# A change to a kernel

A Trainium2 kernel in raw Bass for eight cores. Each change is traced through the code before it is run; then its result is given, and at the end why.

## The inputs

From the reference program:

~~~python
kernel_name = 'mk_xattn_ffn_d4_seqx_r8_328d9b'
~~~

The reference program's inputs, by name, type and shape, before any split over the cores:

~~~text
x: float32 [32, 64, 128]
ctx_1024: float32 [32, 64, 128]
mask_BxS2_if0: int32 [32, 64]
L0_xattn_Wq: float32 [128, 128]
L0_xattn_bq: float32 [128]
L0_xattn_Wk: float32 [128, 128]
L0_xattn_bk: float32 [128]
L0_xattn_Wv: float32 [128, 128]
L0_xattn_bv: float32 [128]
L0_xattn_Wo: float32 [128, 128]
L0_xattn_bo: float32 [128]
L0_ffn_U1: float32 [128, 32]
L0_ffn_V1: float32 [32, 512]
L0_ffn_b1: float32 [512]
L0_ffn_U2: float32 [512, 32]
L0_ffn_V2: float32 [32, 128]
L0_ffn_b2: float32 [128]
L1_xattn_W_ih: float32 [512, 256]
L1_xattn_W_hh: float32 [512, 128]
L1_xattn_b_ih: float32 [512]
L1_xattn_b_hh: float32 [512]
L1_xattn_Wq: float32 [128, 128]
L1_xattn_Wout: float32 [128, 256]
L1_xattn_b_out: float32 [128]
L1_ffn_up: float32 [8, 256, 128]
L1_ffn_gate: float32 [8, 256, 128]
L1_ffn_down: float32 [8, 128, 256]
L1_ffn_router: float32 [8, 128]
L1_ffn_w_up_s: float32 [256, 128]
L1_ffn_w_gate_s: float32 [256, 128]
L1_ffn_w_down_s: float32 [128, 256]
L2_xattn_igate_kernel: float32 [384, 4]
L2_xattn_igate_bias: float32 [4]
L2_xattn_fgate_kernel: float32 [384, 4]
L2_xattn_fgate_bias: float32 [4]
L2_xattn_outnorm_scale: float32 [128]
L2_ffn_w1: float32 [512, 128]
L2_ffn_conv_w: float32 [512, 1, 3]
L2_ffn_conv_b: float32 [512]
L2_ffn_w2: float32 [128, 512]
L3_xattn_Wk: float32 [128, 128]
L3_xattn_bk: float32 [128]
L3_xattn_Wv: float32 [128, 128]
L3_xattn_bv: float32 [128]
L3_xattn_Wq: float32 [128, 128]
L3_xattn_bq: float32 [128]
L3_xattn_Woff: float32 [80, 128]
L3_xattn_boff: float32 [80]
L3_xattn_Wo: float32 [128, 128]
L3_xattn_bo: float32 [128]
L3_ffn_Wr: float32 [128, 8]
L3_ffn_rb: float32 [8]
L3_ffn_W1: float32 [8, 128, 256]
L3_ffn_W2: float32 [8, 256, 128]
L3_ffn_W3: float32 [8, 128, 256]
L3_ffn_Ws1: float32 [128, 256]
L3_ffn_Ws2: float32 [256, 128]
L3_ffn_Ws3: float32 [128, 256]
~~~

## The kernel

This version passes the check below. Parts that the changes do not touch are left out, as marked.

~~~python
import numpy as np
import concourse.bass as bass
import concourse.mybir as mybir
from concourse.bass_utils import run_bass_kernel_spmd
from contextlib import ExitStack
F32 = mybir.dt.float32
BF16 = mybir.dt.bfloat16
I32 = mybir.dt.int32
ALU = mybir.AluOpType
ACT = mybir.ActivationFunctionType
AX = mybir.AxisListType
NCORES = 8
B_ALL, T, D = 32, 64, 128
B = B_ALL // NCORES
TOK = B * T
LN_EPS, HEAD_EPS = 1e-5, 1e-6
GE = "sem-ge"
MAGIC = 1.5 * 2.0 ** 23
BIG = 1e30
SPLIT = T // 2
# ... lines 21 to 23 left out
NB = B * SPLIT
E, HID = 8, 256
KH = HID // 128
FF, RANK = 512, 32
FB = FF // 128
# ... lines 29 to 31 left out
HEADS, HD, NK = 16, 8, 5
HH = HEADS // 2
PTS = HEADS * NK
PAIRS = B // 2
def spread(ap, axis, n):
    shape = list(ap.shape)
    return ap.unsqueeze(axis).broadcast_to(shape[:axis] + [n] + shape[axis:])
def cut(i, n):
    return slice(i * n, i * n + n)
PACKS = {
    "first": [("ident", 128, 128), ("centre", 128, 128), ("mean", 128, 128), ("x", 128, TOK), ("cT", 128, TOK)],
    "attn": [("wq", 128, R * 32), ("wk", 128, R * 32), ("wv", 128, R * 32), ("wo", 128, 4 * 128),
             ("bq", 128, R), ("bk", 128, R), ("bv", 128, R), ("bo", 128, 1)],
    "ffn": [("u1", 128, RANK), ("v1", RANK, FF), ("u2", 128, FB * RANK), ("v2", RANK, D), ("b1", 128, FB), ("b2", 128, 1)],
    "lstm": [("w_x", 128, 512), ("w_a", 128, 512), ("w_h", 128, 512), ("l_wq", 128, 128), ("wout_c", 128, 128),
             ("wout_h", 128, 128), ("b_out", 128, 32), ("b_ih", 128, 512), ("b_hh", 128, 512), ("rowmask", 2, 4 * 32),
             ("colmask", 2, T + 1), ("rowsel", 128, B)],
    "moe1": [("router1", 128, E), ("up1", 128, E * HID), ("gate1", 128, E * HID), ("down1", 128, E * HID),
             ("up1s", 128, HID), ("gate1s", 128, HID), ("down1s", 128, HID), ("rank", 128, E)],
    "mid": [("gw", 128, 3 * 2 * NH), ("gb", 128, 2 * NH), ("scale", 128, 1), ("headmean", 128, 128), ("headcentre", 128, 128),
            ("heads", 128, NH), ("tri", 128, 128), ("causal", 128, 128), ("pick128", NH, NH * 128), ("pick32", NH, 128),
# ... lines 53 to 60 stand in the diff
PIECES = {"mid": 4, "moe1": 8, "moe2": 8}
PICK_PARTS = 3
def build(nc, w, mask, out):
    ctx = ExitStack()
    with ctx:
        def sb(name, shape, dt=F32):
            return ctx.enter_context(nc.sbuf_tensor(name, shape, dt))
        def sem(name):
            return ctx.enter_context(nc.semaphore(name))
        ps = ctx.enter_context(nc.psum_tensor("ps", [128, 8, 512], F32))
        v, loaded = {}, {}
        tiles = {}
        for pack, parts in PACKS.items():
            tiles[pack] = sb("pack_" + pack, [128, sum(c for _, _, c in parts)])
            loaded[pack] = sem("loaded_" + pack)
# ... lines 76 to 80 left out
        mask_loaded = sem("mask_loaded")
        out_stored = sem("out_stored")
# ... lines 83 to 87 left out
        cT = v["cT"]
        ident = v["ident"]
        eps_ln, eps_head = sb("eps_ln", [128, 1]), sb("eps_head", [128, 1])
        consts_ready = sem("consts_ready")
        x_done = sem("x_done")
# ... lines 93 to 95 left out
        v_step, p_step = sem("v_step"), sem("p_step")
        counts = {"v": 0, "p": 0}
        def begin(ins):
            counts["v"] += 1
            ins.then_inc(v_step, 1)
        def end(ins):
            return ins.wait_op(v_step, counts["v"], GE)
        def step(ins):
            begin(end(ins))
        def pstep(pool, ins):
            counts["p"] += 1
            ins.then_inc(p_step, 1)
            pool.wait_ge(p_step, counts["p"])
        LNB = 3
        ln_q, ln_r = sb("ln_q", [128, TOK]), sb("ln_r", [128, TOK])
        ln_centred, ln_squared, ln_var, ln_std, ln_done = [sem("ln_" + s) for s in ("centred", "squared", "var", "std", "done")]
        def ln_index(c, which):
            return 5 + 5 * c + which
        def ln_tensor(pe, h, n, src, cols, centre="centre", mean="mean", alone=False):
            nc.tensor.matmul(ps[:, LNB, 0:cols], v[centre], src, start=True, stop=True).then_inc(ln_centred, 1)
# ... lines 116 to 118 left out
            nc.tensor.matmul(ps[:, LNB, 256:256 + cols], v[mean], ln_q[:, 0:cols], start=True, stop=True).wait_op(ln_squared, n + 1, GE).then_inc(ln_var, 1)
# ... lines 120 to 138 left out
        HAT = NK * HH * T
        shared = sb("shared", [128, 3 * HAT])
# ... lines 141 to 253 left out
        def a1_values(dve, h):
            if h >= 1:
                dve.wait_ge(a1_attended, h)
            for r in range(2):
                half = slice(64 * r, 64 * r + 64)
# ... lines 259 to 264 left out
        def a1_add(dve, part):
# ... lines 266 to 269 left out
            for j in range(B):
                ins = nc.vector.scalar_tensor_tensor(xs[:, j], y[:, j], v["bo"], xs[:, j], ALU.add, ALU.add)
# ... lines 272 to 329 left out
        def f2_scalar(act, at, part):
# ... lines 331 to 334 left out
            for k in range(FB):
                nc.scalar.activation(f2_h[:, k, 0:n], ps[:, 3 + k, 0:n], ACT.Gelu_apprx_tanh,
                                     bias=v["b1"][:, k:k + 1]).wait_op(f2_h_ready, FB * part + k + 1, GE).then_inc(f2_gelu_ready, 1)
# ... lines 338 to 436 left out
        GATES, SC = (0, 1), 2
# ... lines 438 to 463 left out
        L_TOTAL, FILL, FILL_BEFORE, FILL_AFTER = 72, 384, 4, 5
        def l_gpsimd(pool):
# ... lines 466 to 479 left out
            for k in range(3):
# ... lines 481 to 483 left out
                ins = nc.gpsimd.memset(l_ones16[row, :], 1.0)
# ... lines 485 to 489 left out
        def l_pre_tensor(pe):
            have(pe, "lstm")
            nc.tensor.matmul(ps[:, SC, 0:TOK], v["l_wq"], cT, start=True, stop=True).then_inc(l_pre_ready, 1)
            for k in range(2):
                for b in range(B):
                    keys = cT[:, T * b + 32 * k:T * b + 32 * k + 32]
# ... lines 496 to 512 left out
        total = ps[:, SC, L_TOTAL:L_TOTAL + 1]
# ... lines 514 to 522 left out
        def l_fill(count):
            for _ in range(count):
                nc.tensor.matmul(ps[:, SC, 128:128 + FILL], l_fill16[:, 0:128], l_fill16[:, 0:FILL], start=True, stop=True)
# ... lines 526 to 604 left out
        mx_ident = sb("mx_ident", [128, 128], BF16)
# ... lines 606 to 617 left out
        def mx_picks_gpsimd(pool):
# ... lines 619 to 621 left out
            rows = PICK_PARTS * E
# ... lines 623 to 633 left out
        def mx_tensor(pe, h, c, second):
# ... lines 635 to 647 left out
            def weight(kind, e, k):
# ... lines 649 to 651 left out
            def turn():
# ... lines 653 to 708 left out
        def mx_vector(dve, h, c, second, route):
# ... lines 710 to 726 left out
            def product(i):
                if i >= 2:
                    dve.wait_ge(mx_down, 9 * n + i - 1)
                th = mx_th[i % 2][:, 0:KH * cols]
                nc.vector.scalar_tensor_tensor(th, th, 1.0, ps[:, GATE_BANK[i % 2], 0:KH * cols], ALU.add,
                                               ALU.mult).wait_op(mx_tanh_ready, 9 * n + i + 1, GE).then_inc(mx_product, 1)
                dve.wait_ge(mx_product, 9 * n + i + 1)
                nc.vector.tensor_tensor(mx_hid[i % 2][:, 0:KH * cols], th, ps[:, up_bank[i % ahead], 0:KH * cols], ALU.mult).wait_op(mx_up_ready, 9 * n + i + 1, GE).then_inc(mx_hid_ready, 1)
# ... lines 735 to 760 left out
        def mx_scalar(act, h, c, second):
# ... lines 762 to 764 left out
            for i in range(len(ITEMS)):
# ... lines 766 to 768 left out
                nc.scalar.activation(mx_th[i % 2][:, 0:KH * cols], ps[:, GATE_BANK[i % 2], 0:KH * cols], ACT.Tanh,
                                     scale=0.5).wait_op(mx_gate_ready, 9 * n + i + 1, GE).then_inc(mx_tanh_ready, 1)
# ... lines 771 to 785 left out
        def m8_route(h, dve, logits, tiles_, size, n):
# ... lines 787 to 807 left out
            for part in range(PICK_PARTS):
                mine = mx_wtok[0:size, 0:tiles_, cut(part, E)]
                ins = nc.vector.tensor_copy(mine, here(m_w))
# ... lines 811 to 896 left out
        def l5_vector(dve, h0, c):
# ... lines 898 to 915 left out
            for i in range(PAIRS):
                e = l5_e[i][:, :, 0:nq]
                yield h0 + 4 + i
                begin(nc.vector.tensor_tensor(e, ps[:, 6 + i, 0:NH * nq].rearrange("p (h s) -> p h s", h=NH), spread(l5_g[:, i, :], 2, nq), ALU.add).wait_op(l5_mb, 2 * c + i + 1, GE))
                end(nc.vector.tensor_tensor(e.rearrange("p h (b t) -> p h b t", b=2), e.rearrange("p h (b t) -> p h b t", b=2), spread(causal, 1, NH), ALU.min)).then_inc(l5_log, 1)
# ... lines 921 to 932 left out
            end(nc.vector.tensor_tensor(l5_h[:, 0:cols], ps[:, 6, 0:cols], n, ALU.mult)).then_inc(l5_h_ready, 1)
        def l5_scalar(act, h0, c):
# ... lines 935 to 940 left out
            nc.scalar.activation(fa, f, ACT.Abs).wait_op(l5_gcopied, c + 1, GE).then_inc(l5_abs, 1)
            nc.scalar.activation(fa, fa, ACT.Exp, scale=-1.0).wait_op(l5_abs, 3 * c + 1, GE).then_inc(l5_abs, 1)
            nc.scalar.activation(fa, fa, ACT.Ln, bias=1.0).wait_op(l5_abs, 3 * c + 2, GE).then_inc(l5_abs, 1)
            for i in range(PAIRS):
                e = l5_e[i][:, :, 0:nq]
                yield h0 + 5 + i
                nc.scalar.activation(e, e, ACT.Exp).wait_op(l5_log, 2 * c + i + 1, GE).then_inc(l5_d, 1)
            nc.scalar.activation(l5_en[:, 0:cols], ps[:, LNB, 0:cols], ACT.Exp, scale=-1.0).wait_op(l5_fmb, c + 1, GE).then_inc(l5_en_ready, 1)
            yield h0 + 7
            nc.scalar.activation(l5_n[:, 0:cols], ps[:, 6, 256:256 + cols], ACT.Abs).wait_op(l5_sums, 2 * c + 2, GE).then_inc(l5_abs_ready, 1)
        hn = sb("hn", [128, PAIRS * QA])
        def l5_add_vector(dve, c):
            a0, a1 = RANGE_A[c]
            xs = x_bt[:, :, a0:a1]
            nc.vector.scalar_tensor_tensor(xs, hn[:, 0:B * (a1 - a0)].rearrange("p (b t) -> p b t", b=B), v["scale"], xs, ALU.mult, ALU.add).wait_op(ln_done, ln_index(c, 2) + 1, GE).then_inc(x_done, 1)
# ... lines 956 to 958 left out
        b6_abs, b6_mean, b6_wscale = [sb("b6_" + k, [128, 2]) for k in ("abs", "mean", "wscale")]
        b6_ones = sb("b6_ones", [128, 128])
# ... lines 961 to 965 left out
        (b6_wstep, b6_wsum, b6_w_ready, b6_padded, b6_x_turned, b6_xq_ready, b6_xq_turned, b6_xqt_ready, b6_up, b6_u_ready, b6_mid, b6_conv, b6_tanh, b6_silu,
         b6_h_turned, b6_hq_ready, b6_hq_turned, b6_hqt_ready, b6_out) = [sem("b6_" + s) for s in (
             "wstep", "wsum", "w_ready", "padded", "x_turned", "xq_ready", "xq_turned", "xqt_ready", "up", "u_ready", "mid", "conv", "tanh", "silu",
             "h_turned", "hq_ready", "hq_turned", "hqt_ready", "out")]
        def b6_setup_gpsimd(pool):
            nc.gpsimd.memset(b6_u[:, :, :, :], 0.0).then_inc(b6_padded, 1)
            nc.gpsimd.memset(b6_ones[:, :], 1.0).then_inc(b6_padded, 1)
        def b6_weight_sums(dve):
            have(dve, "mid")
            for k in range(2):
                nc.vector.tensor_reduce(b6_abs[:, k:k + 1], b6_w[k], AX.X, ALU.add, apply_absolute_value=True).then_inc(b6_wstep, 1)
# ... lines 977 to 983 stand in the diff
            for k in range(2):
                yield at + 1 + 3 * k
                step(nc.vector.tensor_scalar(b6_w[k], b6_w[k], b6_wscale[:, k:k + 1], MAGIC, ALU.mult, ALU.add))
                yield at + 2 + 3 * k
                step(nc.vector.tensor_scalar(b6_w[k], b6_w[k], MAGIC, 1.0, ALU.subtract, ALU.min))
                yield at + 3 + 3 * k
                end(nc.vector.tensor_scalar(b6_w[k], b6_w[k], -1.0, b6_mean[:, k:k + 1], ALU.max, ALU.mult)).then_inc(b6_w_ready, 1)
        def quantise(c, turned, m, dst, src, size, groups, least, back):
            amax, scale, worth = [t[m][0:size, 0:groups] for t in (b6_amax, b6_scale, b6_back)]
            begin(nc.vector.tensor_reduce(amax, src, AX.X, ALU.max, apply_absolute_value=True).wait_op(turned, c + 1, GE))
# ... lines 994 to 997 left out
            for j in range(groups):
                step(nc.vector.tensor_scalar(dst[:, j], src[:, j], scale[:, j:j + 1], MAGIC, ALU.mult, ALU.add))
                ins = nc.vector.tensor_scalar(dst[:, j], dst[:, j], MAGIC, worth[:, j:j + 1], ALU.subtract, ALU.mult)
# ... lines 1001 to 1003 left out
        def b6_tensor(pe, h, c):
# ... lines 1005 to 1007 left out
            pe.wait_ge(ln_done, ln_index(c, 3) + 1)
# ... lines 1009 to 1037 left out
        def b6_vector(dve, h6, c):
# ... lines 1039 to 1044 left out
            for k in range(FB):
# ... lines 1046 to 1048 left out
                begin(nc.vector.scalar_tensor_tensor(y, b6_u[:, k, :, r0:r1], taps[:, k, 0:1], y, ALU.mult, ALU.add).wait_op(b6_mid, FB * c + k + 1, GE))
                end(nc.vector.scalar_tensor_tensor(y, b6_u[:, k, :, r0 + 2:r1 + 2], taps[:, k, 2:3], y, ALU.mult, ALU.add)).then_inc(b6_conv, 1)
# ... lines 1051 to 1057 left out
            nc.vector.tensor_tensor(xs, ps[:, 6, 0:NB].rearrange("p (b t) -> p b t", b=B), xs, ALU.add).wait_op(b6_out, c + 1, GE).then_inc(x_done, 1)
        def b6_scalar(act, h, c):
# ... lines 1060 to 1063 left out
            nc.scalar.copy(b6_xqt[:, 0:cols], ps[:, 5, 0:cols]).wait_op(b6_xq_turned, c + 1, GE).then_inc(b6_xqt_ready, 1)
            yield h + 2
            act.wait_ge(b6_padded, 1)
            for k in range(FB):
                nc.scalar.copy(b6_u[:, k, :, a0 + 1:a1 + 1], ps[:, 6 + k // 2, cut(k % 2, cols)].rearrange("p (b t) -> p b t", b=B)).wait_op(b6_up, FB * c + 2 * (k // 2) + 2, GE).then_inc(b6_u_ready, 1)
            yield h + 3
            for k in range(FB):
                nc.scalar.activation(b6_h[:, k, :].rearrange("p (b t) -> p b t", b=B), b6_u[:, k, :, r0 + 1:r1 + 1], ACT.Identity,
                                     scale=taps[:, k, 1:2], bias=v["cb"][:, k:k + 1]).wait_op(b6_u_ready, FB * c + k + 1, GE).then_inc(b6_mid, 1)
            yield h + 5
# ... lines 1074 to 1295 stand in the diff
        ALL, WIDE, LAST = (0, 1, 2), (0, 2), (2,)
# ... lines 1297 to 1303 stand in the diff
                SLOTS.append(next(s for s in range(SLOTS[-1] + 1, SLOTS[-1] + 4) if s % 3 in thirds))
        def later_tensor(pe, c):
            a0, a1, na = width(c, False)
            r0, r1, _ = width(c, True)
            def norm(stage, which, src, cols, *weights):
# ... lines 1309 to 1313 left out
                yield from ln_tensor(pe, AT[stage], ln_index(c, which), src, cols, *weights)
# ... lines 1315 to 1323 left out
            yield from b6_tensor(pe, AT["ffn6"], c)
# ... lines 1325 to 1355 left out
            yield from d7_tensor(pe, AT["attn7"], c)
        def last_tensor(pe):
            yield AT["norm8"]
            pe.wait_ge(x_done, done(1, 6))
            pe.wait_ge(d7_added, 2)
            yield from ln_tensor(pe, AT["norm8"], LN_MIX8, x, TOK, alone=True)
# ... lines 1362 to 1433 left out
        def _(pool):
            a1_zero_gpsimd(pool)
            l_gpsimd(pool)
            for h in ROUNDS[1]:
                a1_normalise(nc.gpsimd, h)
            b6_setup_gpsimd(pool)
# ... lines 1440 to 1447 stand in the diff
            drain(ln_tensor(pe, 0, 0, x, TOK))
            have(pe, "attn")
            a1_project(pe, A1_ORDER.index(A1_K))
            pe.wait_ge(ln_done, 1)
            a1_project(pe, A1_ORDER.index(A1_Q))
# ... lines 1453 to 1456 left out
            pe.wait_ge(ln_done, 3)
            l_gates_x(0).then_inc(l_gates_ready, 1)
            rest, meanwhile, pending = in_thirds((early_tensor(pe, 1), early_slot), (prepare_tensor(pe), early_slot), (later_tensor(pe, 0), later_slot))
            for t in range(T):
                if t + 1 == RANGE_0[1][0]:
                    pe.wait_ge(ln_done, 5)
# ... lines 1463 to 1468 left out
        def _(dve):
# ... lines 1470 to 1481 left out
            drain(d7_vector(dve, AT["attn7"], 1))
            drain(last_vector(dve))
        @block.scalar
        def _(act):
            act.wait_ge(consts_ready, 2)
            drain(ln_scalar(act, 0, 0, TOK, eps_ln))
# ... lines 1488 to 1493 left out
            drain(d7_scalar(act, AT["attn7"], 1))
            drain(last_scalar(act))
def constants():
    eye = np.eye(128, dtype=np.float32)
    head = np.kron(np.eye(NH, dtype=np.float32), np.ones((DH, DH), np.float32))
    tri = np.kron(np.eye(2, dtype=np.float32), np.triu(np.ones((T, T), np.float32)))
    rowmask = np.ones((2, 4, 32), np.float32)
# ... lines 1501 to 1503 left out
    colmask = np.zeros((2, T + 1), np.float32)
    colmask[0, :T], colmask[1, T] = -BIG, -BIG
    rowsel = np.zeros((128, B), np.float32)
    for j in range(B):
        rowsel[32 * j + j, j] = 1
# ... lines 1509 to 1518 stand in the diff
        "rank": np.tile(np.arange(E, 0, -1, dtype=np.float32), (128, 1)),
        "headmean": head / np.float32(DH), "headcentre": eye - head / np.float32(DH), "heads": head[:, ::DH],
        "tri": tri, "causal": (tri - 1) * np.float32(BIG), "reset": reset,
# ... lines 1522 to 1531 stand in the diff
    rows = lambda n: np.broadcast_to(a[n].reshape(1, -1), (128, a[n].size))
    o = {}
    for k in "qkv":
        wide = np.zeros((128, R, 32), np.float32)
        wide[:, :, :DR] = a["L0_xattn_W" + k].T.reshape(128, R, DR)
        o["w" + k] = wide.reshape(128, -1)
        tall = np.zeros((B, 32, R), np.float32)
        tall[:, :DR] = a["L0_xattn_b" + k].reshape(R, DR).T
        o["b" + k] = tall.reshape(128, R)
    wo = np.zeros((4, 32, 4, 128), np.float32)
# ... lines 1542 to 1567 left out
    o["router2"], o["rb"] = a["L3_ffn_Wr"], rows("L3_ffn_rb")
    gate = np.concatenate([a["L2_xattn_igate_kernel"], a["L2_xattn_fgate_kernel"]], 1)
    o["gw"] = gate.reshape(3, 128, 2 * NH).transpose(1, 0, 2).reshape(128, -1)
    o["gb"] = np.concatenate([rows("L2_xattn_igate_bias"), rows("L2_xattn_fgate_bias")], 1)
    o["scale"] = col("L2_xattn_outnorm_scale")
    o["w1"] = a["L2_ffn_w1"].T
    o["w2"] = a["L2_ffn_w2"].T.reshape(FB, 128, 128).transpose(1, 0, 2).reshape(128, -1)
    o["taps"] = a["L2_ffn_conv_w"].reshape(FB, 128, 3).transpose(1, 0, 2).reshape(128, -1)
# ... lines 1576 to 1583 stand in the diff
    at = 0
    for name, rows, columns in parts:
        whole[:rows, at:at + columns] = values[name]
        at += columns
    return whole
def build_program():
# ... lines 1590 to 1592 left out
    out = nc.dram_tensor("out_x", (D, TOK), F32, kind="ExternalOutput").ap()
    build(nc, w, mask, out)
    return nc
def kernel(**inputs):
    a = {n: np.asarray(t) for n, t in inputs.items()}
    shared = constants() | laid_out(a)
    maps = []
    kept = {n: pack(PACKS[n], shared) for n in PACKS if n not in ("first", "mid")}
    for core in range(NCORES):
        mine = slice(B * core, B * core + B)
# ... lines 1603 to 1613 left out
~~~

## The check

Each version is built for the chip and then run in the instruction-level simulator with its race detector on. The run must end, and the outputs must be finite and agree with the reference within bounds. A version can fail by a data race, a semaphore race, a deadlock, NaN or inf, wrong values, a read of memory that it has not written, or a refusal by the build. The simulator fills memory that was never written with NaN and refuses most reads of bytes that still belong to an earlier tile. The race detector takes semaphore waits and drains, with what follows from them, as order. Queue order serves between TensorE's matmuls and transposes, except in the row-tile case below; on another engine it does not order a compute instruction's write after an earlier compute instruction's read, whatever the distance. It also counts as data races, when nothing orders them, two engines on one PSUM bank and 32-partition quadrant, reads included; two matmuls from different row tiles of one tiling mode into one bank and quadrant; and two Pool instructions in which different Q7 cores both read or both write the same 16 partitions, the cores being counted from each operand's start partition. A wait on an engine's compute instruction covers its earlier compute instructions. Most reads of SBUF or PSUM bytes last written under another tensor's name are refused, padding included.

## Change 1, to the kernel above

~~~diff
--- before.py
+++ after.py
@@ -53,8 +53,8 @@
             ("reset", NH, TOK), ("ctok", 128, PAIRS * D),
             ("w1", 128, FF), ("w2", 128, FF), ("taps", 128, FB * 3), ("cb", 128, FB),
             ("k_w", 128, 128), ("v_w", 128, 128), ("q_w", 128, 128), ("off_w", 128, PTS), ("o_w", 128, 128),
-            ("k_b", 128, 1), ("v_b", 128, D), ("q_b", 128, 1), ("o_b", 128, 1), ("off_b", 128, PTS),
-            ("ref", 128, PTS), ("keys", 128, T), ("loc", 128, 2), ("kmask", 128, 4), ("vmask", 128, 2 * 4)],
+            ("k_b", 128, D), ("v_b", 128, D), ("q_b", 128, 1), ("q_row", 128, D), ("o_b", 128, 1), ("off_b", 128, PTS),
+            ("ref", 128, PTS), ("minus_key", 128, 1), ("loc", 128, 2)],
     "moe2": [("router2", 128, E), ("rb", 128, E), ("up2", 128, E * HID), ("gate2", 128, E * HID), ("down2", 128, E * HID),
              ("up2s", 128, HID), ("gate2s", 128, HID), ("down2s", 128, HID)],
 }
@@ -977,7 +977,7 @@
         def b6_weight_means(pe):
             pe.wait_ge(b6_wstep, 2)
             pe.wait_ge(b6_padded, 2)
-            nc.tensor.matmul(ps[:, 7, 500:502], b6_ones[:, :], b6_abs[:, :], start=True, stop=True).wait_op(d7_kt_ready, 1, GE).then_inc(b6_wsum, 1)
+            nc.tensor.matmul(ps[:, 7, 500:502], b6_ones[:, :], b6_abs[:, :], start=True, stop=True).wait_op(d7_kr_ready, 1, GE).then_inc(b6_wsum, 1)
         def b6_weights(dve, at):
             begin(nc.vector.tensor_scalar(b6_mean[:, :], ps[:, 7, 500:502], 1.0 / (D * FF), 1e-5, ALU.mult, ALU.max).wait_op(b6_wsum, 1, GE))
             step(nc.vector.reciprocal(b6_wscale[:, :], b6_mean[:, :]))
@@ -1074,222 +1074,192 @@
             nc.scalar.activation(b6_th[:, :], b6_h[:, :, :].rearrange("p k n -> p (k n)"), ACT.Tanh, scale=0.5).wait_op(b6_conv, FB * (c + 1), GE).then_inc(b6_tanh, 1)
             yield h + 7
             nc.scalar.copy(b6_hqt[:, :], ps[:, 5, :]).wait_op(b6_hq_turned, c + 1, GE).then_inc(b6_hqt_ready, 1)
+        BLOCKS = HH // 2
+        CHUNK = BLOCKS * NB
+        ROWS = PICK_PARTS * NK * HH
         d7_xn = sb("d7_xn", [128, NB])
         d7_q = sb("d7_q", [128, NB])
-        d7_kt = sb("d7_kt", [128, TOK])
-        d7_kb = sb("d7_kb", [128, B, 4, T])
-        d7_vr = sb("d7_vr", [128, B, D])
-        d7_vb = sb("d7_vb", [128, B, 4, 2, 32])
+        d7_qt = sb("d7_qt", [128, D])
+        d7_kr, d7_vr = sb("d7_kr", [128, B, D]), sb("d7_vr", [128, B, D])
+        d7_kvb = sb("d7_kvb", [128, B, HEADS // 2, 2, 2, HD])
+        d7_fold = sb("d7_fold", [ROWS, NK * HH])
+        d7_sel = sb("d7_sel", [ROWS, NK, HH, T], BF16)
+        d7_parts = sb("d7_parts", [128, 2, PICK_PARTS, NK * HH], BF16)
+        d7_ixt = sb("d7_ixt", [ROWS, 2 * NB], BF16)
         d7_maskf = sb("d7_maskf", [128, T])
         d7_len, d7_linv = sb("d7_len", [128, 1]), sb("d7_linv", [128, 1])
+        d7_base = [sb(f"d7_base{k}", [128, PTS]) for k in range(2)]
         d7_ix, d7_y, d7_r = [sb("d7_" + k, [128, PTS]) for k in ("ix", "y", "r")]
-        d7_hat = [shared[:, cut(k, HAT)].rearrange("p (n m) -> p n m", m=T) for k in range(2)]
-        d7_prod = shared[:, cut(2, HAT)].rearrange("p (n m) -> p n m", m=T)
-        d7_at = [sb(f"d7_at{k}", [128, 4 * NB]) for k in range(2)]
-        d7_ctx = sb("d7_ctx", [128, NB])
+        d7_hat = [shared[:, cut(k, CHUNK)] for k in range(2 * NK)]
+        d7_prod = sb("d7_prod", [128, NK * HH * HD])
+        d7_v = [sb(f"d7_v{k}", [128, NK * HH * HD]) for k in range(2)]
+        d7_ctok, d7_ctx = sb("d7_ctok", [128, D]), sb("d7_ctx", [128, NB])
         d7_sc, d7_mx, d7_sum, d7_rcp = [[sb(f"d7_{k}{i}", [128, n]) for i in range(2)] for k, n in (("sc", NK * HH), ("mx", HH), ("sum", HH), ("rcp", HH))]
-        (d7_kv, d7_kt_ready, d7_vr_ready, d7_kb_ready, d7_vb_ready, d7_len_ready, d7_qp, d7_q_ready, d7_off, d7_ix_ready, d7_scored, d7_first_hat, d7_share, d7_abs, d7_hat_ready, d7_prod_ready,
-         d7_shift, d7_exp, d7_att, d7_w, d7_w_last, d7_summed, d7_at_copied, d7_attended, d7_ctx_copied, d7_out) = [sem("d7_" + s) for s in (
-             "kv", "kt_ready", "vr_ready", "kb_ready", "vb_ready", "len_ready", "qp", "q_ready", "off", "ix_ready", "scored", "first_hat", "share", "abs", "hat_ready", "prod_ready",
-             "shift", "exp", "att", "w", "w_last", "summed", "at_copied", "attended", "ctx_copied", "out")]
-        POINTS = [(0, 2), (2, NK)]
-        W_AT = 13
-        D7_MISC, D7_Q, D7_OFF, D7_CTX, D7_OUT = 2, 0, 128, 256, 384
-        d7_added, d7_half = sem("d7_added"), sem("d7_half")
+        (d7_kv, d7_kr_ready, d7_vr_ready, d7_zeroed, d7_table, d7_sel_ready, d7_qp, d7_q_ready, d7_off, d7_parts_ready, d7_turned, d7_ixt_ready, d7_spread, d7_abs, d7_hat_ready,
+         d7_sampled, d7_v_copied, d7_scored, d7_shift, d7_exp, d7_ctx_ready, d7_ctx_turned, d7_ctx_copied, d7_out, d7_added, d7_qt_ready) = [sem("d7_" + s) for s in (
+             "kv", "kr_ready", "vr_ready", "zeroed", "table", "sel_ready", "qp", "q_ready", "off", "parts_ready", "turned", "ixt_ready", "spread", "abs", "hat_ready",
+             "sampled", "v_copied", "scored", "shift", "exp", "ctx_ready", "ctx_turned", "ctx_copied", "out", "added", "qt_ready")]
+        D7_MISC, D7_SAMPLES, D7_OFF, D7_TURN, D7_OUT = 0, 1, NB, 2 * NB, NB
+        SPREAD_BANKS = ((D7_MISC, D7_MISC), (D7_MISC, LNB))
+        SAMPLES = ps[:, D7_SAMPLES:D7_SAMPLES + 2, :].rearrange("p a b -> p (a b)")[:, 0:NK * BLOCKS * 32].rearrange("p (n s d) -> p n s d", s=2, d=HD)
+        def d7_chunk(k, hh):
+            return 4 + k + 6 * hh
         def d7_pre_tensor(pe, at):
-            nc.tensor.matmul(ps[:, 4, 0:TOK], v["k_w"], cT, start=True, stop=True).then_inc(d7_kv, 1)
-            for b in range(B):
-                yield at + 1 + b // 2
-                for dup in range(2):
-                    mm = nc.tensor.matmul(ps[64 * dup:64 * dup + 64, LNB, cut(b, D)], cT[:, cut(b, T)], v["v_w"], start=True, stop=True)
-            mm.then_inc(d7_kv, 1)
+            for bank, weight in ((4, "k_w"), (LNB, "v_w")):
+                for b in range(B):
+                    if bank == LNB:
+                        yield at + 1 + b // 2
+                    for dup in range(2):
+                        mm = nc.tensor.matmul(ps[64 * dup:64 * dup + 64, bank, cut(b, D)], cT[:, cut(b, T)], v[weight], start=True, stop=True)
+                mm.then_inc(d7_kv, 1)
         def d7_pre_vector(dve, at):
-            nc.vector.tensor_scalar(d7_kt[:, :], ps[:, 4, 0:TOK], v["k_b"], None, ALU.add).wait_op(d7_kv, 1, GE).then_inc(d7_kt_ready, 1)
+            nc.vector.tensor_tensor(d7_kr[:, :, :], ps[:, 4, :].rearrange("p (b d) -> p b d", b=B), spread(v["k_b"], 1, B), ALU.add).wait_op(d7_kv, 1, GE).then_inc(d7_kr_ready, 1)
             yield at + 2
             nc.vector.tensor_tensor(d7_vr[:, :, :], ps[:, LNB, :].rearrange("p (b d) -> p b d", b=B), spread(v["v_b"], 1, B), ALU.add).wait_op(d7_kv, 2, GE).then_inc(d7_vr_ready, 1)
             begin(nc.vector.tensor_copy(d7_maskf[:, :], mask_rows[:, :]).wait_op(mask_loaded, 16, GE))
             step(nc.vector.tensor_reduce(d7_len[:, :], d7_maskf[:, :], AX.X, ALU.add))
             step(nc.vector.tensor_scalar(d7_len[:, :], d7_len[:, :], -1.0, float(T - 1), ALU.mult, ALU.add))
             step(nc.vector.reciprocal(d7_linv[:, :], d7_len[:, :]))
+            step(nc.vector.tensor_tensor(d7_base[1][:, :], v["off_b"], v["ref"], ALU.add))
+            step(nc.vector.tensor_scalar(d7_base[0][:, :], d7_base[1][:, :], v["loc"][:, 0:1], None, ALU.add))
+            step(nc.vector.tensor_scalar(d7_base[1][:, :], d7_base[1][:, :], v["loc"][:, 1:2], None, ALU.add))
+        D7_TABLE = 2 * 2
         def d7_setup_gpsimd(pool):
-            pool.wait_ge(d7_kt_ready, 1)
-            for b in range(B):
-                nc.gpsimd.tensor_tensor(d7_kb[:, b], spread(d7_kt[:, cut(b, T)], 1, 4), spread(v["kmask"], 2, T), ALU.mult).then_inc(d7_kb_ready, 1)
-            pool.wait_ge(d7_vr_ready, 1)
-            vmask = v["vmask"].rearrange("p (j h) -> p j h", j=2)
-            for b in range(B):
-                for jj in range(2):
-                    nc.gpsimd.tensor_tensor(d7_vb[:, b, :, jj, :].rearrange("p x (h d) -> p x h d", h=4), d7_vr[:, b, :].rearrange("p (x h d) -> p x h d", x=4, h=4),
-                                            spread(spread(vmask[:, jj, :], 1, 4), 3, HD), ALU.mult).then_inc(d7_vb_ready, 1)
+            pstep(pool, nc.gpsimd.tensor_copy(d7_fold[:, :], ident[0:ROWS, cut(0, NK * HH)]))
+            for part in range(1, PICK_PARTS):
+                pstep(pool, nc.gpsimd.tensor_tensor(d7_fold[:, :], d7_fold[:, :], ident[0:ROWS, cut(part, NK * HH)], ALU.add))
+            for k in range(NK):
+                nc.gpsimd.tensor_copy(d7_sel[:, k, :, :], spread(d7_fold[:, k:NK * HH:NK], 2, T)).then_inc(d7_sel_ready, 1)
+            nc.gpsimd.memset(d7_kvb[:, :, :, :, :, :], 0.0).then_inc(d7_zeroed, 1)
+            pool.wait_ge(d7_zeroed, 1)
+            for s, (rows, ready) in enumerate(((d7_kr, d7_kr_ready), (d7_vr, d7_vr_ready))):
+                pool.wait_ge(ready, 1)
+                for g in range(2):
+                    half = slice(T * g, T * g + T)
+                    nc.gpsimd.tensor_scalar(d7_kvb[half, :, :, g, s, :], rows[half].rearrange("p b (x g d) -> p b x g d", g=2, d=HD)[:, :, :, g, :],
+                                            -0.5, None, ALU.mult).then_inc(d7_table, 1)
         def d7_tensor(pe, h, c):
             if c == 0:
                 pe.wait_ge(l_y_ready, T)
-            nc.tensor.matmul(ps[:, D7_MISC, D7_Q:D7_Q + NB], v["q_w"], d7_xn[:, :], start=True, stop=True).wait_op(ln_done, ln_index(c, 4) + 1, GE).then_inc(d7_qp, 1)
+            else:
+                pe.wait_ge(d7_added, 1)
+            nc.tensor.matmul(ps[:, D7_MISC, 0:NB], v["q_w"], d7_xn[:, :], start=True, stop=True).wait_op(ln_done, ln_index(c, 4) + 1, GE)
+            nc.tensor.matmul(ps[:, D7_SAMPLES, 0:D], d7_xn[:, :], v["q_w"], start=True, stop=True).then_inc(d7_qp, 1)
             yield h + 1
             nc.tensor.matmul(ps[:, D7_MISC, D7_OFF:D7_OFF + PTS], d7_q[:, :], v["off_w"], start=True, stop=True).wait_op(d7_q_ready, c + 1, GE).then_inc(d7_off, 1)
-            pe.wait_ge(d7_kb_ready, B)
-            for turn in range(B):
-                yield h + 1 + turn
-                if turn == 2:
-                    pe.wait_ge(d7_half, c + 1)
-                for n in range(4):
-                    xx = 2 * (n % 2) + turn // 2
-                    b = (n % 2 + n // 2 + 2 * (turn % 2)) % B
-                    part = slice(32 * xx, 32 * xx + 32)
-                    mm = nc.tensor.matmul(ps[32 * b:32 * b + 32, xx // 2, cut(xx % 2, 4 * T)], d7_q[part, cut(b, SPLIT)],
-                                          d7_kb[part, b, :, :].rearrange("p a b -> p (a b)"), start=True, stop=True)
-                if turn == 1:
-                    mm.then_inc(d7_half, 1)
-            mm.then_inc(d7_scored, 1)
-            pe.wait_ge(d7_vb_ready, 2 * B)
-            def attend(hh):
-                pe.wait_ge(d7_at_copied, 2 * c + hh + 1)
-                for b in range(B):
-                    for jj in range(2):
-                        for y in range(2):
-                            xx = 2 * hh + y
-                            col = NB * (2 * y + jj) + SPLIT * b
-                            mm = nc.tensor.matmul(ps[32 * xx:32 * xx + 32, D7_MISC, D7_CTX + SPLIT * b:D7_CTX + SPLIT * b + SPLIT], d7_vb[:, b, xx, jj, :], d7_at[hh][:, col:col + SPLIT], start=jj == 0, stop=jj == 1)
-                mm.then_inc(d7_attended, 1)
-            if c == 1:
-                pe.wait_ge(d7_att, 2 * c + 1)
-                l_fill(14)
+            yield h + 3
+            pe.wait_ge(d7_parts_ready, c + 1)
             for hh in range(2):
+                mm = nc.tensor.matmul(ps[0:ROWS, D7_MISC, D7_TURN + NB * hh:D7_TURN + NB * hh + NB], d7_parts[:, hh].rearrange("p a b -> p (a b)"), mx_ident[:, :],
+                                      start=True, stop=True)
+            mm.then_inc(d7_turned, 1)
+            def sample(hh, k):
                 u = 2 * c + hh
-                for turn, pr in enumerate((2, 3, 0, 1) if c == hh == 1 else range(4)):
-                    yield h + W_AT + 4 * hh + turn
-                    if pr % 2 == 0:
-                        if c == hh == 1 and pr == 2:
-                            pe.wait_ge(d7_w_last, 1)
-                        else:
-                            pe.wait_ge(d7_w, min(2 * u + pr // 2 + 1, 7))
-                    for k in range(NK):
-                        at = HH * k + 2 * pr
-                        mm = nc.tensor.matmul(ps[:, hh, cut(pr, NB)], d7_hat[hh][:, at:at + 2, :].rearrange("p a b -> p (a b)"), ident, start=k == 0, stop=k == NK - 1)
-                mm.then_inc(d7_summed, 1)
-                if c == 0:
-                    yield h + W_AT + 4 + 4 * hh
-                    attend(hh)
-            if c == 1:
-                attend(0)
-                attend(1)
-            yield h + W_AT + 9
+                if k == 0:
+                    pe.wait_ge(d7_table, D7_TABLE)
+                    pe.wait_ge(d7_qt_ready, c + 1)
+                    if u > 0:
+                        pe.wait_ge(d7_scored, u)
+                        pe.wait_ge(d7_v_copied, u)
+                pe.wait_ge(d7_hat_ready, 5 * u + k + 1)
+                for y in range(BLOCKS):
+                    n = BLOCKS * k + y
+                    for b in range(B):
+                        mm = nc.tensor.matmul(ps[32 * b:32 * b + 32, D7_SAMPLES + n // 16, cut(n % 16, 32)], d7_hat[NK * hh + k][:, NB * y + SPLIT * b:NB * y + SPLIT * b + SPLIT],
+                                              d7_kvb[:, b, BLOCKS * hh + y].rearrange("p g s d -> p (g s d)"), start=True, stop=True)
+                if k == NK - 1:
+                    mm.then_inc(d7_sampled, 1)
+            pe.wait_ge(d7_sel_ready, NK)
+            for hh in range(2):
+                for k in range(NK):
+                    yield h + d7_chunk(k, hh)
+                    n = NK * hh + k
+                    q = 2 * NK * c + n
+                    if n == 0:
+                        pe.wait_ge(d7_ixt_ready, c + 1)
+                    elif c == 0:
+                        pe.wait_ge(d7_abs, q)
+                    elif n >= 2:
+                        pe.wait_ge(d7_abs, q - 1)
+                    for y in range(BLOCKS):
+                        mm = nc.tensor.matmul(ps[:, SPREAD_BANKS[c][n % 2], cut(y, NB)], d7_sel[:, k, 2 * y:2 * y + 2, :].rearrange("p a b -> p (a b)"), d7_ixt[:, cut(hh, NB)],
+                                              start=True, stop=True)
+                    mm.then_inc(d7_spread, 1)
+                    if k > 0:
+                        sample(hh, k - 1)
+                yield h + d7_chunk(NK, hh)
+                sample(hh, NK - 1)
+            yield h + d7_chunk(NK, 1) + 2
+            pe.wait_ge(d7_ctx_ready, 2 * c + 2)
+            nc.tensor.transpose(ps[:, D7_MISC, 0:NB], d7_ctok[:, :], ident).then_inc(d7_ctx_turned, 1)
+            yield h + d7_chunk(NK, 1) + 3
             nc.tensor.matmul(ps[:, D7_MISC, D7_OUT:D7_OUT + NB], v["o_w"], d7_ctx[:, :], start=True, stop=True).wait_op(d7_ctx_copied, c + 1, GE).then_inc(d7_out, 1)
-        def distances(engine, hh, g):
-            first, end = POINTS[g]
-            points = d7_ix[:, NK * HH * hh:NK * HH * hh + NK * HH].rearrange("p (h k) -> p k h", k=NK)[:, first:end, :]
-            return engine.tensor_tensor(d7_hat[hh][:, :, :].rearrange("p (k h) m -> p k h m", k=NK)[:, first:end, :, :], spread(points, 3, T),
-                                        spread(spread(v["keys"], 1, HH), 1, end - first), ALU.subtract)
-        def weigh_points(engine, hh, part):
-            some = slice(HH // 2 * part, HH // 2 * part + HH // 2)
-            hat = d7_hat[hh][:, :, :].rearrange("p (k h) m -> p k h m", k=NK)[:, :, some, :]
-            return engine.tensor_tensor(hat, hat, spread(d7_sc[hh][:, :].rearrange("p (k h) -> p k h", k=NK)[:, :, some], 3, T), ALU.mult)
         def d7_vector(dve, h, c):
             yield h + 1
             ix, y, r = d7_ix[:, :], d7_y[:, :], d7_r[:, :]
             length, inverse = d7_len[:, :], d7_linv[:, :]
-            begin(nc.vector.tensor_tensor(ix, ps[:, D7_MISC, D7_OFF:D7_OFF + PTS], v["off_b"], ALU.add).wait_op(d7_off, c + 1, GE))
-            step(nc.vector.tensor_tensor(ix, ix, v["ref"], ALU.add))
-            step(nc.vector.tensor_scalar(ix, ix, v["loc"][:, c:c + 1], None, ALU.add))
+            nc.vector.tensor_tensor(d7_qt[:, :], ps[:, D7_SAMPLES, 0:D], v["q_row"], ALU.add).wait_op(d7_qp, c + 1, GE).then_inc(d7_qt_ready, 1)
+            begin(nc.vector.tensor_tensor(ix, ps[:, D7_MISC, D7_OFF:D7_OFF + PTS], d7_base[c][:, :], ALU.add).wait_op(d7_off, c + 1, GE))
             step(nc.vector.tensor_scalar(y, ix, inverse, MAGIC, ALU.mult, ALU.add))
             step(nc.vector.tensor_scalar(y, y, MAGIC, length, ALU.subtract, ALU.mult))
             step(nc.vector.tensor_tensor(r, ix, y, ALU.subtract))
             yield h + 2
             step(nc.vector.tensor_scalar(y, r, inverse, 0.0, ALU.mult, ALU.is_lt))
             step(nc.vector.scalar_tensor_tensor(r, y, length, r, ALU.mult, ALU.add))
-            step(nc.vector.tensor_scalar(r, r, 1.0 / (T - 1), 2.0, ALU.mult, ALU.mult))
-            step(nc.vector.tensor_scalar(r, r, -1.0, 1.0, ALU.add, ALU.add))
-            step(nc.vector.tensor_scalar(r, r, float(T), -1.0, ALU.mult, ALU.add))
-            end(nc.vector.tensor_scalar(ix, r, 0.5, None, ALU.mult)).then_inc(d7_ix_ready, 1)
-            dve.wait_ge(d7_ix_ready, c + 1)
-            if c == 1:
-                dve.wait_ge(d7_summed, 1)
-                begin(distances(nc.vector, 0, 0))
-                hat = d7_hat[0][:, HH * POINTS[0][0]:HH * POINTS[0][1], :].rearrange("p a b -> p (a b)")
-                step(nc.vector.scalar_tensor_tensor(hat, hat, -1.0, hat, ALU.mult, ALU.min))
-                end(nc.vector.tensor_scalar(hat, hat, 1.0, 0.0, ALU.add, ALU.max)).then_inc(d7_first_hat, 1)
-            def product(hh, g):
-                q, (first, end) = 4 * c + 2 * hh + g, POINTS[g]
-                some = slice(HH * first, HH * end)
-                if g == 0:
-                    dve.wait_ge(d7_scored, c + 1)
-                ready, count = (d7_first_hat, 1) if q == 4 else (d7_hat_ready, q + 1 - c)
-                nc.vector.tensor_tensor(d7_prod[:, some, :].rearrange("p (k x h) m -> p k x (h m)", k=end - first, x=2),
-                                        d7_hat[hh][:, some, :].rearrange("p (k x h) m -> p k x (h m)", k=end - first, x=2),
-                                        spread(ps[:, hh, :].rearrange("p (x m) -> p x m", x=2), 1, end - first),
-                                        ALU.mult).wait_op(ready, count, GE).then_inc(d7_prod_ready, 1)
-            def total(hh, g):
-                q, (first, end) = 4 * c + 2 * hh + g, POINTS[g]
-                some = slice(HH * first, HH * end)
-                begin(nc.vector.tensor_reduce(d7_sc[hh][:, some], d7_prod[:, some, :], AX.X, ALU.add).wait_op(d7_prod_ready, q + 1, GE))
-            def shift(hh):
+            step(nc.vector.tensor_scalar(ix, r, float(T) / (T - 1), -0.5, ALU.mult, ALU.add))
+            halves = d7_ix[:, :].rearrange("p (a b) -> p a b", a=2)
+            for part in range(PICK_PARTS):
+                mine = d7_parts[:, :, part, :]
+                ins = nc.vector.tensor_copy(mine, halves)
+                if part < PICK_PARTS - 1:
+                    step(ins)
+                    step(nc.vector.tensor_tensor(halves, halves, mine, ALU.subtract))
+            end(ins).then_inc(d7_parts_ready, 1)
+            for hh in range(2):
+                u = 2 * c + hh
+                for k in range(NK):
+                    yield h + d7_chunk(k, hh)
+                    hat = d7_hat[NK * hh + k]
+                    nc.vector.tensor_scalar(hat, hat, -1.0, 0.0, ALU.add, ALU.min).wait_op(d7_abs, NK * u + k + 1, GE).then_inc(d7_hat_ready, 1)
+                yield h + d7_chunk(NK, hh)
+                dve.wait_ge(d7_qt_ready, c + 1)
+                prod = d7_prod[:, :].rearrange("p (k m) -> p k m", k=NK)
                 sc = d7_sc[hh][:, :].rearrange("p (k h) -> p k h", k=NK)
-                step(nc.vector.tensor_reduce(d7_mx[hh][:, :], d7_sc[hh][:, :].rearrange("p (k h) -> p h k", k=NK), AX.X, ALU.max))
+                sc_last = d7_sc[hh][:, :].rearrange("p (k h) -> p h k", k=NK)
+                nc.vector.tensor_tensor(d7_prod[:, :].rearrange("p (k h d) -> p k h d", k=NK, h=HH), SAMPLES[:, :, 0, :].rearrange("p (k h) d -> p k h d", k=NK),
+                                        spread(d7_qt[:, cut(hh, HH * HD)].rearrange("p (h d) -> p h d", h=HH), 1, NK), ALU.mult).wait_op(d7_sampled, u + 1, GE).then_inc(d7_scored, 1)
+                dve.wait_ge(d7_scored, u + 1)
+                begin(nc.vector.tensor_reduce(d7_sc[hh][:, :], d7_prod[:, :].rearrange("p (n d) -> p n d", d=HD), AX.X, ALU.add))
+                step(nc.vector.tensor_reduce(d7_mx[hh][:, :], sc_last, AX.X, ALU.max))
                 end(nc.vector.tensor_tensor(sc, sc, spread(d7_mx[hh][:, :], 1, NK), ALU.subtract)).then_inc(d7_shift, 1)
-            def softmax(hh):
-                u = 2 * c + hh
-                sc = d7_sc[hh][:, :].rearrange("p (k h) -> p k h", k=NK)
-                begin(nc.vector.tensor_reduce(d7_sum[hh][:, :], d7_sc[hh][:, :].rearrange("p (k h) -> p h k", k=NK), AX.X, ALU.add).wait_op(d7_exp, u + 1, GE))
+                yield h + d7_chunk(NK, hh) + 1
+                begin(nc.vector.tensor_reduce(d7_sum[hh][:, :], sc_last, AX.X, ALU.add).wait_op(d7_exp, u + 1, GE))
                 step(nc.vector.reciprocal(d7_rcp[hh][:, :], d7_sum[hh][:, :]))
-                end(nc.vector.scalar_tensor_tensor(sc, sc, 0.5, spread(d7_rcp[hh][:, :], 1, NK), ALU.mult, ALU.mult)).then_inc(d7_att, 1)
-            for hh in range(2):
-                yield h + 7 + 4 * hh
-                product(hh, 0)
-                if c == hh == 1:
-                    softmax(0)
-                yield h + 8 + 4 * hh
-                total(hh, 0)
-                yield h + 9 + 4 * hh
-                product(hh, 1)
-                yield h + 10 + 4 * hh
-                total(hh, 1)
-                shift(hh)
-                yield h + 11 + 4 * hh
-                if c == 0 or hh == 1:
-                    softmax(hh)
-            if c == 1:
-                dve.wait_ge(d7_att, 2 * c + 2)
-                weigh_points(nc.vector, 1, 1).then_inc(d7_w_last, 1)
-            yield h + W_AT + 9
+                step(nc.vector.tensor_tensor(sc, sc, spread(d7_rcp[hh][:, :], 1, NK), ALU.mult))
+                dve.wait_ge(d7_v_copied, u + 1)
+                step(nc.vector.tensor_tensor(d7_prod[:, :].rearrange("p (n d) -> p n d", d=HD), d7_v[hh][:, :].rearrange("p (n d) -> p n d", d=HD), spread(d7_sc[hh][:, :], 2, HD), ALU.mult))
+                end(nc.vector.tensor_reduce(d7_ctok[:, cut(hh, HH * HD)], prod.rearrange("p k m -> p m k"), AX.X, ALU.add)).then_inc(d7_ctx_ready, 1)
+            yield h + d7_chunk(NK, 1) + 4
             dve.wait_ge(d7_out, c + 1)
             r0, r1 = RANGE_B[c]
             xs = x_bt[:, :, r0:r1]
             nc.vector.scalar_tensor_tensor(xs, ps[:, D7_MISC, D7_OUT:D7_OUT + NB].rearrange("p (b t) -> p b t", b=B), v["o_b"], xs, ALU.add, ALU.add).then_inc(d7_added, 1)
         def d7_scalar(act, h, c):
             yield h
-            nc.scalar.activation(d7_q[:, :], ps[:, D7_MISC, D7_Q:D7_Q + NB], ACT.Identity, bias=v["q_b"]).wait_op(d7_qp, c + 1, GE).then_inc(d7_q_ready, 1)
-            for hh in range(2):
-                for g, (first, end) in enumerate(POINTS):
-                    q = 4 * c + 2 * hh + g
-                    buffer = d7_hat[hh][:, HH * first:HH * end, :].rearrange("p a b -> p (a b)")
-                    if q == 4:
-                        continue
-                    yield h + 4 + 4 * hh + 2 * g
-                    act.wait_ge(d7_share, q + 1 - c)
-                    nc.scalar.activation(buffer, buffer, ACT.Abs).then_inc(d7_abs, 1)
-                    yield h + 5 + 4 * hh + 2 * g
-                    nc.scalar.activation(buffer, buffer, ACT.Relu, scale=-1.0, bias=1.0).wait_op(d7_abs, q + 1 - c, GE).then_inc(d7_hat_ready, 1)
-                if hh == 1:
-                    for k in range(2):
-                        yield h + 11 + 4 * k
-                        nc.scalar.activation(d7_sc[k][:, :], d7_sc[k][:, :], ACT.Exp, scale=0.5 * HD ** -0.5).wait_op(d7_shift, 2 * c + k + 1, GE).then_inc(d7_exp, 1)
+            nc.scalar.activation(d7_q[:, :], ps[:, D7_MISC, 0:NB], ACT.Identity, bias=v["q_b"]).wait_op(d7_qp, c + 1, GE).then_inc(d7_q_ready, 1)
+            yield h + 3
+            nc.scalar.copy(d7_ixt[:, :], ps[0:ROWS, D7_MISC, D7_TURN:D7_TURN + 2 * NB]).wait_op(d7_turned, c + 1, GE).then_inc(d7_ixt_ready, 1)
             for hh in range(2):
                 u = 2 * c + hh
-                yield h + W_AT + 3 + 4 * hh
-                nc.scalar.copy(d7_at[hh][:, :], ps[:, hh, :]).wait_op(d7_summed, u + 1, GE).then_inc(d7_at_copied, 1)
-            yield h + W_AT + 8
-            nc.scalar.copy(d7_ctx[:, :], ps[:, D7_MISC, D7_CTX:D7_CTX + NB]).wait_op(d7_attended, 2 * c + 2, GE).then_inc(d7_ctx_copied, 1)
-        def d7_gpsimd(pool, c):
-            pool.wait_ge(d7_ix_ready, c + 1)
-            for hh in range(2):
-                if c == 1:
-                    pool.wait_ge(d7_summed, hh + 1)
-                for g in range(1 if c == 1 and hh == 0 else 0, 2):
-                    distances(nc.gpsimd, hh, g).then_inc(d7_share, 1)
-            for hh in range(2):
-                pool.wait_ge(d7_att, 2 * c + hh + 1)
-                for part in range(1 if c == hh == 1 else 2):
-                    weigh_points(nc.gpsimd, hh, part).then_inc(d7_w, 1)
+                for k in range(NK):
+                    yield h + d7_chunk(k, hh)
+                    n = NK * hh + k
+                    nc.scalar.activation(d7_hat[n], ps[:, SPREAD_BANKS[c][n % 2], :], ACT.Abs, bias=v["minus_key"]).wait_op(d7_spread, 2 * NK * c + n + 1, GE).then_inc(d7_abs, 1)
+                yield h + d7_chunk(NK, hh)
+                nc.scalar.copy(d7_v[hh][:, :].rearrange("p (n d) -> p n d", d=HD), SAMPLES[:, :, 1, :]).wait_op(d7_sampled, u + 1, GE).then_inc(d7_v_copied, 1)
+                nc.scalar.activation(d7_sc[hh][:, :], d7_sc[hh][:, :], ACT.Exp, scale=HD ** -0.5).wait_op(d7_shift, u + 1, GE).then_inc(d7_exp, 1)
+            yield h + d7_chunk(NK, 1) + 2
+            nc.scalar.copy(d7_ctx[:, :], ps[:, D7_MISC, 0:NB]).wait_op(d7_ctx_turned, c + 1, GE).then_inc(d7_ctx_copied, 1)
         def width(c, second):
             r0, r1 = (RANGE_B if second else RANGE_A)[c]
             return r0, r1, B * (r1 - r0)
@@ -1297,7 +1267,7 @@
         NORM, AT = 2, {}
         SLOTS = [0]
         for stage, units, thirds in (("norm4", NORM, ALL), ("mix4", len(ITEMS) + 3, LAST), ("norm5", NORM, ALL), ("lstm5", 8, LAST), ("heads5", NORM, ALL),
-                                     ("norm6", NORM, ALL), ("ffn6", 9, WIDE), ("norm7", NORM, ALL), ("attn7", W_AT + 10, ALL), ("norm8", NORM, ALL),
+                                     ("norm6", NORM, ALL), ("ffn6", 9, WIDE), ("norm7", NORM, ALL), ("attn7", 20, ALL), ("norm8", NORM, ALL),
                                      ("route8", ROUTE, ALL), ("mix8", len(ITEMS) + 2, WIDE)):
             AT[stage] = len(SLOTS)
             for _ in range(units):
@@ -1440,8 +1410,6 @@
             l5_setup_gpsimd(pool)
             mx_picks_gpsimd(pool)
             d7_setup_gpsimd(pool)
-            for c in range(2):
-                d7_gpsimd(pool, c)
         @block.tensor
         def _(pe):
             have(pe, "first")
@@ -1509,10 +1477,6 @@
     reset = np.zeros((NH, TOK), np.float32)
     reset[:, ::T] = -BIG
     time = np.tile(np.arange(SPLIT, dtype=np.float32), B)
-    vmask = np.zeros((128, 2, 4), np.float32)
-    for j in range(2):
-        for dup in range(2):
-            vmask[64 * dup:64 * dup + 64, j, 2 * j + dup] = 1
     return {
         "ident": eye, "centre": eye - np.float32(1 / D), "mean": np.full((128, 128), 1 / D, np.float32),
         "rowmask": rowmask.reshape(2, -1), "colmask": colmask, "rowsel": rowsel,
@@ -1522,10 +1486,8 @@
         "pick128": np.kron(np.eye(NH, dtype=np.float32), np.ones((1, 128), np.float32)),
         "pick32": np.kron(np.eye(NH, dtype=np.float32), np.ones((1, DH), np.float32)),
         "ref": np.tile(np.arange(-NK // 2, NK + -NK // 2, dtype=np.float32), (128, HEADS)),
-        "keys": np.tile(np.arange(T, dtype=np.float32), (128, 1)),
+        "minus_key": -np.tile(np.arange(T, dtype=np.float32), 2)[:, None],
         "loc": np.stack([time, time + SPLIT], 1),
-        "kmask": np.tile(np.kron(np.eye(4, dtype=np.float32), np.ones((HD, 1), np.float32)), (4, 1)),
-        "vmask": vmask.reshape(128, -1),
     }
 def laid_out(a):
     col = lambda n: a[n].reshape(-1, 128).T
@@ -1576,8 +1538,8 @@
     o["cb"] = col("L2_ffn_conv_b")
     for k, n in (("k_w", "Wk"), ("v_w", "Wv"), ("q_w", "Wq"), ("off_w", "Woff"), ("o_w", "Wo")):
         o[k] = a["L3_xattn_" + n].T
-    o["k_b"], o["q_b"], o["o_b"] = col("L3_xattn_bk"), col("L3_xattn_bq"), col("L3_xattn_bo")
-    o["v_b"], o["off_b"] = rows("L3_xattn_bv"), rows("L3_xattn_boff")
+    o["q_b"], o["o_b"] = col("L3_xattn_bq"), col("L3_xattn_bo")
+    o["k_b"], o["v_b"], o["q_row"], o["off_b"] = rows("L3_xattn_bk"), rows("L3_xattn_bv"), rows("L3_xattn_bq"), rows("L3_xattn_boff")
     return o
 def pack(parts, values):
     whole = np.zeros((128, sum(c for _, _, c in parts)), np.float32)
~~~

### Trace

1. Hunks in order.
- PACKS "mid": `k_b` widens from 1 to 128, `q_row` (128) and `minus_key` (1) enter, and `keys`, `kmask`, `vmask` leave. Net +180 columns.
- `b6_weight_means`: the wait moves from `d7_kt_ready` to `d7_kr_ready`.
- The d7 section: new tiles and semaphores, banks 0 (`D7_MISC`), 1 and 2 (`SAMPLES`) and LNB = 3. The sampling moves to TensorE. `d7_gpsimd` goes.
- Slots of "attn7": W_AT + 10 = 23 becomes 20.
- Pool block: the `d7_gpsimd` loop is removed.
- `constants` and `laid_out`: the matching names change.

2. Sizes. B = 4, NB = 128, BLOCKS = 4, CHUNK = 512, ROWS = 3*5*8 = 120. `shared` holds 3*2560 = 7680 columns and the ten hats take 5120. The pack's +180 divides by its 4 pieces. Tiles change by about +18.6 KB against -13.3 KB. The full SBUF total cannot be formed because other allocations are left out. The semaphore tuple has 26 targets and 26 names.

3. Keys and values. `d7_pre_tensor` fills bank 4 and then LNB with 4*128 = 512 columns each, and `mm.then_inc(d7_kv, 1)` fires once per bank. The vector waits for 1 and 2. `spread(v["k_b"], 1, B)` is [128, 4, 128], which matches. The earlier owner of columns 256 to 511 of bank 4 is not shown.

4. Pool setup. `d7_fold` sums three 40-column slices of `ident`, so row r selects column r mod 40, with `pstep` after each write. The slice `k:NK*HH:NK` has 8 elements. `d7_sel_ready` reaches 5, as `pe.wait_ge(d7_sel_ready, NK)` needs. Is the half-partition write a Q7 core race with the memset? The second half starts at 64, so core 0 writes partitions 64 to 79, which core 4 cleared. `pool.wait_ge(d7_zeroed, 1)` stands between them. `d7_table` reaches 4 = D7_TABLE. The memset names five free dims, all contiguous. Whether the builder merges them is not shown.

5. Arithmetic. Before, r/63*2-1+1, times 64, minus 1, halved, gives r*64/63 - 0.5, which the single new line computes. The three bf16 parts restore ix almost to fp32. Rows are part*40 + 5h + k, and `d7_sel[:, k, 2 * y:2 * y + 2, :]` picks heads 2y and 2y+1 on partitions (g, t). `Abs` with `minus_key` gives |ix - t|. The add of -1 and min with 0 give the negative hat, and the table carries -0.5, so each sample has factor +0.5. Exp scale HD**-0.5 and a softmax without 0.5 agree with that. `d7_base[0]` is formed before `d7_base[1]` is overwritten, with a step between.

6. Bank 0. Columns are q 0:128, off 128:208, turn 256:512. PE rewrites bank 0 after `d7_q_ready`, `d7_parts_ready` and `d7_ixt_ready`, which cover its readers. With c = 0, spread n waits `d7_abs` >= n, so the read of n-1 is over. With c = 1, banks alternate 0 and 3; n = 2 waits 11 and n = 9 waits 18, each the end of the read two back. The transpose at the end follows `d7_ctx_ready`, and the output matmul follows `d7_ctx_copied`. For c = 1 the first matmul waits `d7_added` 1. This bank closes.

7. Samples. n = 4k + y runs 0 to 19: n = 15 ends bank 1 at column 511, and n = 16 to 19 take bank 2 columns 0:128. `SAMPLES` reads exactly those 640 columns. The output at partitions 32b is a column tile and nothing accumulates. Before the next half, PE waits `d7_scored` u and `d7_v_copied` u, so PE against either reader is ordered.

8. Do the two readers of `SAMPLES` exclude each other? The vector reads slot 0: `nc.vector.tensor_tensor(d7_prod..., SAMPLES[:, :, 0, :]...).wait_op(d7_sampled, u + 1, GE).then_inc(d7_scored, 1)`. The scalar engine reads slot 1: `nc.scalar.copy(d7_v[hh]..., SAMPLES[:, :, 1, :]).wait_op(d7_sampled, u + 1, GE).then_inc(d7_v_copied, 1)`. Both cover banks 1 and 2 on all 128 partitions. Both are released by the same increment.

9. Could another wait order them? On the vector, the product is preceded by `dve.wait_ge(d7_qt_ready, c + 1)`, its own semaphore, and by the hats, which wait for `d7_abs`. `dve.wait_ge(d7_v_copied, u + 1)` comes only later, before the value product. On the scalar engine the copy follows the last Abs; the wait on `d7_shift` belongs to the Exp after the copy. Nothing on that queue waits for `d7_scored`. In c = 1 both generators are drained alone, so no work of another stage stands between: the vector goes from hat 4 to the product and the scalar engine from Abs 4 to the copy. With u = 2 both wait for `d7_sampled` >= 3 and then read together. The PSUM page of the Trainium skill counts ScalarE read with VectorE read on one bank and quadrant as a collision, even at disjoint columns. The check counts it as a data race.

10. The remaining buffers. Is `d7_prod` rewritten under the final reduce of the previous half? The next product waits for `d7_sampled`, which follows PE's wait on hats issued after that reduce, so it is ordered. `d7_hat` in c = 1 is rewritten after a later PE spread, which covers the earlier reads. `d7_parts` in c = 1 follows `d7_off` 2.

11. Deadlock. Turn is at h+3, spreads at h+4 to h+8, the last sample at h+9, and the second half is six later. The transpose is at h+17, the output at h+18 and the addition at h+19, inside 20 units. Each producer sits at the same or an earlier slot than its waiter, and no removed semaphore is still awaited in the printed lines.

12. Ranking. The values agree on paper and the waits can be met. The unordered pair of reads of banks 1 and 2 by VectorE and ScalarE has no closing line and recurs in each half. The unseen space total and the memset's dims are lesser doubts. The forecast is a data race by PSUM bank conflict.

Verdict before the run: it fails with a data race (chance of passing: 4 in 100).

### Result

The version failed with a data race.

~~~text
PsumBankConflict: PSUM bank conflict (core 0): Activation READ(ps) and the earlier DVE READ(ps) both use PSUM bank 1, partitions 0-31, and nothing orders them: the earlier instruction is DVE instruction #937 and engine Activation is only synchronized with DVE instructions through #936.
Prior Instruction I-5913 : DVE TensorTensor wait:S[d7_sampled]>=1 out=[dt.float32@d7_prod_set:[[320, 128], [1, 320]]] in=[dt.float32@ps_set+512:[[4096, 128], [16, 40], [1, 8]], dt.float32@d7_qt_set:[[128, 128], [0, 5], [1, 64]]] op=AluOpType.mult  update:S[d7_scored]++1
Current Instruction I-6595 : ACT TensorCopy wait:S[d7_sampled]>=1 out=[dt.float32@d7_v0_set:[[320, 128], [1, 320]]] in=[dt.float32@ps_set+520:[[4096, 128], [16, 40], [1, 8]]]  update:S[d7_v_copied]++1
Prior Instruction Traceback:
  File
~~~

## Trying a fix

Steps 8 and 9 found this. DVE #937 is the product with `in=ps_set+512` and ACT I-6595 is the copy with `in=ps_set+520`, both released by `d7_sampled` >= 1 in bank 1. DVE is known only through #936. The copy has to wait for `d7_scored` instead, which follows both the product and the samples.

~~~diff
--- before.py
+++ after.py
@@ -1257,5 +1257,5 @@
                     nc.scalar.activation(d7_hat[n], ps[:, SPREAD_BANKS[c][n % 2], :], ACT.Abs, bias=v["minus_key"]).wait_op(d7_spread, 2 * NK * c + n + 1, GE).then_inc(d7_abs, 1)
                 yield h + d7_chunk(NK, hh)
-                nc.scalar.copy(d7_v[hh][:, :].rearrange("p (n d) -> p n d", d=HD), SAMPLES[:, :, 1, :]).wait_op(d7_sampled, u + 1, GE).then_inc(d7_v_copied, 1)
+                nc.scalar.copy(d7_v[hh][:, :].rearrange("p (n d) -> p n d", d=HD), SAMPLES[:, :, 1, :]).wait_op(d7_scored, u + 1, GE).then_inc(d7_v_copied, 1)
                 nc.scalar.activation(d7_sc[hh][:, :], d7_sc[hh][:, :], ACT.Exp, scale=HD ** -0.5).wait_op(d7_shift, u + 1, GE).then_inc(d7_exp, 1)
             yield h + d7_chunk(NK, 1) + 2
~~~

Each copy now follows the product of its half, which itself waited for `d7_sampled` u + 1, so both the read pair and the matmul writes are ordered in all four halves. No cycle arises: the product waits for nothing after the copy, and the Exp behind the copy already waited for later vector work. What remains is a second fault hidden behind the first, in bank reuse against left-out stages or in values never yet compared; both look unlikely. Chance of passing: 86 in 100.

The patched version passed the check.

The run confirms the patched wait: the check passes, with nothing hidden behind the first fault; the patched version was not run on a chip. The patch cures the fault, since the copy now follows the product in all four halves. It gives up the overlap of those two reads of `SAMPLES`, which the bank rule forbids. The copy did not have to be the one that waits, as the text before the patch says: a wait of the product for `d7_v_copied` at `u + 1` would order the two reads as well. The forecast's doubt about left-out stages did not come true.

## Why change 1 failed

The rule is in the check and on the PSUM page of the Trainium skill: two engines on one bank and 32-partition quadrant collide, reads included. That page measured such ScalarE and VectorE reads on trn2 as `PSUM_COLLISION` with mostly wrong data, so on a chip the two reads can raise that error and return wrong data where they overlap. This kernel was not run on one.

Before the change, the scalar copy of `ps[:, hh, :]` waited for `d7_summed`, whose matmuls followed the weighing, the softmax and so the vector's product.

The trace in hindsight. The forecast before the run was right, and steps 8 and 9 decided it. Step 9 illustrates the pair with c = 1, u = 2; the message reports the first half of c = 0, which step 12's "recurs in each half" covers.

The patched version, which differs only in that wait, settles for the simulator check the doubts about the space total in step 2, bank 4's earlier owner in step 3 and the memset's five dims in step 4. It also bears out the values of step 5 and the absence of a deadlock in step 11. The doubts of steps 2 and 3 rested on left-out lines, and that of step 4 on how the builder treats the dims; each said so.

To carry over. When a change lets VectorE and ScalarE each read part of one PSUM result, check by bank and 32-partition quadrant that one read is ordered after the other's completion, directly or through other waits; a shared wait on the producing matmul does not order them against each other, even with disjoint columns.
